# A change to a kernel

A Trainium2 kernel in Tile for eight cores. Each change is traced through the code before it is run; then its result is given, and at the end why.

## The inputs

From the reference program:

~~~python
kernel_name = 'mk_seq_postln_d1_jaxref_r4_a786d5'
_drawn_inputs = setup_float32
def setup_float32(seed: int=0):
    np.random.seed(seed)
    _w = jnp.asarray
    def _L0_attn_setup():
        import jax, jax.numpy as jnp
        import numpy as np
        B, N, E, H = (2, 512, 256, 16)
        D = E // H
        LN_EPS = 1e-05
        key = jax.random.key(0)
        k1, k2 = jax.random.split(key)
        x = jax.random.normal(k1, (B, N, E), dtype=jnp.float32)
        gamma = jnp.ones((E,), dtype=jnp.float32)
        beta = jnp.zeros((E,), dtype=jnp.float32)
        w_qkv = jax.random.normal(k2, (3 * E, E), dtype=jnp.float32) * E ** (-0.5)
        return {'x': x, 'gamma': gamma, 'beta': beta, 'w_qkv': w_qkv}
    _L0_attn_in = _L0_attn_setup()
    def _L0_ffn_setup():
        import jax, jax.numpy as jnp
        import numpy as np
        D_IN, D_HID = (256, 1024)
        def _ternary(key, shape):
            return jax.random.randint(key, shape, -1, 2).astype(jnp.float32)
        def _tlin(x, w, s):
            return jnp.einsum('bsi,oi->bso', x, w) * s
        key = jax.random.key(0)
        ks = jax.random.split(key, 12)
        inv = lambda fan: 1.0 / np.sqrt(fan).astype(np.float32)
        return {'x': jax.random.normal(ks[0], (4, 512, D_IN), dtype=jnp.float32), 'w1_w': _ternary(ks[1], (D_HID, D_IN)), 'w1_s': jax.random.uniform(ks[2], (D_HID,), dtype=jnp.float32) * inv(D_IN), 'w2_w': _ternary(ks[3], (D_HID, D_IN)), 'w2_s': jax.random.uniform(ks[4], (D_HID,), dtype=jnp.float32) * inv(D_IN), 'h1_w': _ternary(ks[5], (D_HID, D_HID)), 'h1_s': jax.random.uniform(ks[6], (D_HID,), dtype=jnp.float32) * inv(D_HID), 'h2_w': _ternary(ks[7], (D_HID, D_HID)), 'h2_s': jax.random.uniform(ks[8], (D_HID,), dtype=jnp.float32) * inv(D_HID), 'w3_w': _ternary(ks[9], (D_IN, D_HID)), 'w3_s': jax.random.uniform(ks[10], (D_IN,), dtype=jnp.float32) * inv(D_HID)}
    _L0_ffn_in = _L0_ffn_setup()
    _d = {'L0_attn_x': _L0_attn_in['x'], 'L0_attn_gamma': _L0_attn_in['gamma'], 'L0_attn_beta': _L0_attn_in['beta'], 'L0_attn_w_qkv': _L0_attn_in['w_qkv'], 'L0_ffn_w1_w': _L0_ffn_in['w1_w'], 'L0_ffn_w1_s': _L0_ffn_in['w1_s'], 'L0_ffn_w2_w': _L0_ffn_in['w2_w'], 'L0_ffn_w2_s': _L0_ffn_in['w2_s'], 'L0_ffn_h1_w': _L0_ffn_in['h1_w'], 'L0_ffn_h1_s': _L0_ffn_in['h1_s'], 'L0_ffn_h2_w': _L0_ffn_in['h2_w'], 'L0_ffn_h2_s': _L0_ffn_in['h2_s'], 'L0_ffn_w3_w': _L0_ffn_in['w3_w'], 'L0_ffn_w3_s': _L0_ffn_in['w3_s']}
    _x0 = _d['L0_attn_x']
    _d['L0_attn_x'] = jax.random.normal(jax.random.fold_in(jax.random.key(0), 1), (1, 4096, 256), dtype=_x0.dtype)
    del _x0
    return _d
def setup_float32(seed=0):
    import zlib
    import numpy as np
    out = dict(_drawn_inputs(seed))
    spreads = {'L0_attn_gamma': (1.0, 0.2), 'L0_attn_beta': (0.0, 0.1)}
    factors = {'L0_ffn_w1_w': 8.0,
     'L0_ffn_w1_s': 8.0,
     'L0_ffn_w2_w': 8.0,
     'L0_ffn_w2_s': 8.0,
     'L0_ffn_h1_w': 8.0,
     'L0_ffn_h1_s': 8.0,
     'L0_ffn_h2_w': 8.0,
     'L0_ffn_h2_s': 8.0,
     'L0_ffn_w3_w': 8.0,
     'L0_ffn_w3_s': 8.0}
    for name, (base, spread) in spreads.items():
        noise = np.random.default_rng([zlib.crc32(name.encode()), seed]).standard_normal(out[name].shape)
        drawn = base * np.exp(spread * noise) if base else spread * noise
        out[name] = jnp.asarray(drawn.astype(out[name].dtype))
    for name, factor in factors.items():
        out[name] = (out[name] * factor).astype(out[name].dtype)
    return out
def setup_inputs():
    return {k: jnp.asarray(v).astype(jnp.bfloat16) for k, v in setup_float32(0).items()}
~~~

## The kernel

This version passes the check below.

~~~python
from collections import deque
import concourse.bass as bass
import concourse.tile as tile
from concourse import mybir
ACT = mybir.ActivationFunctionType
ALU = mybir.AluOpType
AX = mybir.AxisListType
BF = mybir.dt.bfloat16
F32 = mybir.dt.float32
I32 = mybir.dt.int32
N, E, HID = 4096, 256, 1024
NCH = 8
CH = 512
LIMIT = 64.0
GROUP = [list(range(8))]
ALL = ("core_a", "core_b", "hbm")
WCOL = {"w1": 0, "w2": 256, "h1": 512, "h2": 1536, "w3": 2560}
WTOT = 2816
WORDER = ("w1", "w2", "h1", "h2")
def input_shard_spec():
    spec = {}
    for n in ("w1", "w2", "h1", "h2"):
        spec[f"L0_ffn_{n}_w"] = (ALL, None)
        spec[f"L0_ffn_{n}_s"] = (ALL,)
    spec["L0_ffn_w3_w"] = (None, ALL)
    return spec
def _rsqrt(nc, pool, out, var, eps, n, tag):
    shape = [128, n]
    v = pool.tile(shape, F32, name=f"rv_{tag}", tag=f"rv{n}")
    sh = pool.tile(shape, I32, name=f"rs_{tag}", tag=f"rs{n}")
    y = pool.tile(shape, F32, name=f"ry_{tag}", tag=f"ry{n}")
    t = pool.tile(shape, F32, name=f"rt_{tag}", tag=f"rt{n}")
    a = pool.tile(shape, F32, name=f"ra_{tag}", tag=f"ra{n}")
    nc.vector.tensor_scalar_add(v[:], var, eps)
    nc.vector.tensor_scalar(sh[:], v[:].bitcast(I32), 1, None, op0=ALU.logical_shift_right)
    nc.vector.tensor_scalar(y[:].bitcast(I32), sh[:], -1.0, float(0x5F3759DF), op0=ALU.mult, op1=ALU.add)
    if n == 1:
        nc.vector.scalar_tensor_tensor(t[:], y[:], y[:], v[:], op0=ALU.mult, op1=ALU.mult)
    else:
        nc.vector.tensor_mul(a[:], y[:], y[:])
        nc.vector.tensor_mul(t[:], a[:], v[:])
    nc.vector.tensor_scalar(a[:], t[:], 0.375, -1.25, op0=ALU.mult, op1=ALU.add)
    nc.vector.tensor_mul(a[:], a[:], t[:])
    nc.vector.scalar_tensor_tensor(out, a[:], 1.875, y[:], op0=ALU.add, op1=ALU.mult)
class Clock:
    def __init__(self):
        self.t = 0.0
        self.due = []
        self.tasks = deque()
        self.hold = 0.0
    def later(self, ns, fn):
        self.due.append((self.t + ns, fn))
    def tick(self, dt, budget):
        now = [d for d in self.due if d[0] <= self.t]
        self.due = [d for d in self.due if d[0] > self.t]
        for _, fn in now:
            fn()
        while self.tasks and self.t >= self.hold and self.tasks[0][0] <= budget:
            cost, fn, hold = self.tasks.popleft()
            self.hold = self.t + hold
            budget -= cost
            fn()
        self.t += dt
def kernel(tc, ins, outs):
    nc = tc.nc
    x = ins["L0_attn_x"][0]
    out = outs[0][0]
    pid = nc.sync.partition_id()
    with (
        tc.sbuf_pool(name="const", bufs=1) as const,
        tc.sbuf_pool(name="big", bufs=1) as big,
        tc.sbuf_pool(name="work", bufs=2) as work,
        tc.sbuf_pool(name="pp", bufs=8) as pp,
        tc.sbuf_pool(name="small", bufs=2) as small,
        tc.psum_pool(name="ps_s", bufs=3) as ps_s,
        tc.psum_pool(name="ps_o", bufs=1) as ps_o,
        tc.psum_pool(name="ps_m", bufs=1) as ps_m,
    ):
        xn = [big.tile([128, 8, 2, 128], BF, name=f"xn{b}") for b in range(4)]
        x1p = [big.tile([128, 8, 32], BF, name=f"x1p{b}") for b in range(4)]
        wall = big.tile([128, 8, WTOT], BF, name="wall")
        x1q = [big.tile([128, 8, 32], BF, name=f"x1q{b}") for b in range(4)]
        peaks = big.tile([1, 8, 16], F32, name="peaks")
        shared = [t[:] for t in xn] + [t[:] for t in x1p] + [t[:] for t in x1q] + [wall[:], peaks[:]]
        with (
            tc.manual_schedule(engines={mybir.EngineType.PE, mybir.EngineType.Activation, mybir.EngineType.DVE, mybir.EngineType.Pool}),
            tc.collective(replica_groups=GROUP, shared_outs=shared, sems=18) as cc,
        ):
            body(tc, nc, ins, x, out, pid, const, big, work, pp, small, ps_s, ps_o, ps_m, cc,
                 xn, x1p, x1q, peaks, wall)
def body(tc, nc, ins, x, out, pid, const, big, work, pp, small, ps_s, ps_o, ps_m, cc, xn, x1p, x1q, peaks, wall):
    sems = list(cc.sems)
    def bank(pattern=None, n=512, dt=F32, **kw):
        v = ps_m.tile([128, 512 if dt is F32 else 1024], dt, name="m", tag="m")[:, 0:n]
        return v.rearrange(pattern, **kw) if pattern else v
    def slot(pattern=None, n=512, dt=F32, **kw):
        v = ps_s.tile([128, 512 if dt is F32 else 1024], dt, name="sl", tag="s")[:, 0:n]
        return v.rearrange(pattern, **kw) if pattern else v
    def broadcast(dst, src, **kw):
        sem = sems.pop(0)
        inc = cc.remote_dma_broadcast_einops(dst, src, remote_sem=sem, **kw)
        cc.wait_inc(sem, inc, acquire=[dst])
    xres = big.tile([128, 4, E], BF, name="xres")
    def load_rows(b):
        nc.sync.dma_start(out=xres[:, b, :], in_=x[bass.ds(pid * 128 + 1024 * b, 128), :])
    gb = const.tile([4, 128], BF, name="gb")
    nc.scalar.dma_start(out=gb[0:2, :], in_=ins["L0_attn_gamma"].rearrange("(a b) -> a b", a=2))
    nc.scalar.dma_start(out=gb[2:4, :], in_=ins["L0_attn_beta"].rearrange("(a b) -> a b", a=2))
    load_rows(0)
    wq = const.tile([96, E], BF, name="wq")
    nc.sync.dma_start(
        out=wq[:], in_=ins["L0_attn_w_qkv"].rearrange("(a r) c -> a r c", a=3)[:, bass.ds(pid * 32, 32), :])
    for b in range(1, 4):
        load_rows(b)
    wraw = big.tile([128, WTOT], BF, name="wraw")
    sc = const.tile([128, 6], BF, name="sc")
    for i, n in enumerate(("h1", "h2", "w1", "w2")):
        k = WORDER.index(n)
        nc.scalar.dma_start(out=sc[:, k : k + 1], in_=ins[f"L0_ffn_{n}_s"].rearrange("(p o) -> p o", o=1))
        src = ins[f"L0_ffn_{n}_w"]
        w = src.shape[1]
        eng = nc.scalar if i == 0 else nc.sync
        eng.dma_start(out=wraw[:, WCOL[n] : WCOL[n] + w], in_=src[:, :])
    nc.sync.dma_start(out=wraw[:, 2560:2816].rearrange("p (a h) -> p a h", a=2),
                      in_=ins["L0_ffn_w3_w"].rearrange("(a p) h -> p a h", a=2))
    nc.sync.dma_start(out=sc[:, 4:6], in_=ins["L0_ffn_w3_s"].rearrange("(a p) -> p a", a=2))
    ident = const.tile([128, 128], BF, name="ident")
    nc.gpsimd.memset(ident[:], 1.0)
    nc.gpsimd.affine_select(out=ident[:], in_=ident[:], pattern=[[-1, 128]], base=0, channel_multiplier=1,
                            compare_op=ALU.is_equal, fill=0.0)
    wqk = const.tile([128, 2, 2, 2, 2, 32], BF, name="wqk")
    nc.gpsimd.memset(wqk[:], 0.0)
    V = big.tile([128, 32, 2, 32], BF, name="V")
    nc.gpsimd.memset(V[:], 0.0)
    nc.gpsimd.memset(V[:, :, :, 16:17], 1.0)
    QT = big.tile([128, N], BF, name="QT")
    KT = big.tile([128, N], BF, name="KT")
    gbT = const.tile([128, 4], F32, name="gbT")
    wv = const.tile([128, 2, 32], BF, name="wv")
    def norm_rows(bs, tag):
        n = len(bs)
        st = small.tile([128, n, 6], F32, name=f"st_{tag}")
        mv = small.tile([128, n, 2], F32, name=f"mv_{tag}")
        rs = small.tile([128, n], F32, name=f"rs_{tag}")
        z = work.tile([128, n, E], BF, name=f"z_{tag}")
        for i, b in enumerate(bs):
            nc.vector.bn_stats(st[:, i, :], xres[:, b, :])
            nc.vector.bn_aggr(mv[:, i, :], st[:, i, :])
        yield
        _rsqrt(nc, small, rs[:], mv[:, :, 1], 1e-5, n, tag)
        for i, b in enumerate(bs):
            nc.vector.tensor_scalar(z[:, i, :], xres[:, b, :], mv[:, i, 0:1], rs[:, i : i + 1],
                                    op0=ALU.subtract, op1=ALU.mult)
        yield z
    def send_rows(z, i, b, place):
        tp = place("p (k q) -> p k q", 256, BF, k=2)
        for kt in range(2):
            nc.tensor.transpose(tp[:, kt, :], z[:, i, 128 * kt : 128 * kt + 128], ident[:])
        xo = work.tile([128, 2, 128], BF, name="xo", bufs=4)
        nc.vector.tensor_scalar(xo[:, 0, :], tp[:, 0, :], gbT[:, 0:1], gbT[:, 2:3], op0=ALU.mult, op1=ALU.add)
        nc.vector.tensor_scalar(xo[:, 1, :], tp[:, 1, :], gbT[:, 1:2], gbT[:, 3:4], op0=ALU.mult, op1=ALU.add)
        broadcast(xn[b][:].rearrange("p r k q -> p r (k q)"), xo[:].rearrange("p k q -> p (k q)"),
                  repeat="R p f -> S p R f")
    scf = const.tile([128, 6], F32, name="scf")
    wpk = work.tile([128, WTOT], BF, name="wpk", bufs=1)
    def scale_weights():
        nc.scalar.activation(scf[:], sc[:], ACT.Copy)
        for i, (lo, hi) in enumerate(((0, 256), (256, 512), (512, 1536), (1536, 2560), (2560, 2688), (2688, 2816))):
            nc.scalar.activation(wraw[:, lo:hi], wraw[:, lo:hi], ACT.Copy, scale=scf[:, i : i + 1])
    def flip_weights(c, place, act):
        n = min(8, 22 - c)
        tp = place("p (a b) -> p a b", 128 * n, BF, a=n)
        for i in range(n):
            nc.tensor.transpose(tp[:, i, :], wraw[:, 128 * (c + i) : 128 * (c + i) + 128], ident[:])
        if act:
            nc.scalar.activation(wpk[:, 128 * c : 128 * (c + n)], tp.rearrange("p a b -> p (a b)"), ACT.Copy)
        else:
            nc.vector.tensor_copy(wpk[:, 128 * c : 128 * (c + n)], tp.rearrange("p a b -> p (a b)"))
        if c == 16:
            broadcast(wall[:], wpk[:], repeat="R p f -> S p R f")
    def qk_part(j, a, place, act):
        b, jj = divmod(j, 2)
        pj = place()
        for kt in range(2):
            nc.tensor.matmul(pj.rearrange("p (r q) -> p r q", r=4), wqk[:, a, kt].rearrange("p a h d -> p (a h d)"),
                             xn[b][:, 4 * jj : 4 * jj + 4, kt, :], start=kt == 0, stop=kt == 1)
        d = (QT, KT)[a][:, CH * j : CH * j + CH]
        if a == 0 and act:
            nc.scalar.activation(d, pj, ACT.Copy)
        elif a == 0:
            nc.vector.tensor_copy(d, pj)
        elif act:
            nc.scalar.activation(d, pj, ACT.Identity, bias=kbias[:])
        else:
            nc.vector.tensor_scalar(d, pj, kbias[:], None, op0=ALU.add)
    def v_part(js, place):
        n = 4 * len(js)
        pv = place("p (t f) -> p t f", 32 * n, t=n)
        for i in range(n):
            b, t = divmod(4 * js[0] + i, 8)
            for kt in range(2):
                nc.tensor.matmul(pv[:, i, :], xn[b][:, t, kt, :], wv[:, kt, :], start=kt == 0, stop=kt == 1)
        nc.vector.tensor_copy(V[:, 4 * js[0] : 4 * js[0] + n, :, 0:16], pv.rearrange("p t (h d) -> p t h d", h=2))
    gbp = slot(None, 4, BF)
    nc.tensor.transpose(gbp, gb[:], ident[0:4, 0:4])
    nc.scalar.activation(gbT[:], gbp, ACT.Copy)
    wp = slot("p (k q) -> p k q", 192, BF, k=2)
    for kt in range(2):
        nc.tensor.transpose(wp[:, kt, :], wq[:, 128 * kt : 128 * kt + 128], ident[0:96, 0:96])
    for a in range(2):
        for kt in range(2):
            nc.scalar.activation(
                wqk[:, a, kt, :, :, 0:16],
                wp[:, kt, 32 * a : 32 * a + 32].rearrange("p (o h d) -> p o h d", o=1, h=2)
                .broadcast_to([128, 2, 2, 16]), ACT.Copy, scale=0.25 if a == 0 else 1.0)
    nc.scalar.activation(wv[:], wp[:, :, 64:96], ACT.Copy)
    r0, r1, r23 = norm_rows([0], "a"), norm_rows([1], "b"), norm_rows([2, 3], "c")
    next(r0)
    z0 = next(r0)
    kbias = const.tile([128, 1], F32, name="kbias")
    sel = const.tile([128, 64], BF, name="sel")
    next(r1)
    send_rows(z0, 0, 0, slot)
    scale_weights()
    z1 = next(r1)
    nc.vector.tensor_reduce(kbias[:], ident[:, 16::32], axis=AX.X, op=ALU.add)
    nc.vector.tensor_add(sel[:], ident[:, 0:64], ident[:, 64:128])
    send_rows(z1, 0, 1, slot)
    next(r23)
    def lows(j, a):
        return [max(0, 128 * (2 * a + par - 4 * j)) for par in range(2)]
    def spare_p(par):
        return sqs[1][:, :, CH * par : CH * par + CH]
    def scores(j, a, again=None):
        sts = []
        for par in range(2):
            kt = 2 * a + par
            lo = max(0, 128 * (kt - 4 * j))
            s = ps_s.tile([128, 2, CH], F32, name="s")
            for h in range(2):
                g = 32 * (2 * par + h)
                nc.tensor.matmul(s[:, h, lo:], KT[g : g + 32, 128 * kt : 128 * kt + 128],
                                 QT[g : g + 32, CH * j + lo : CH * j + CH], start=True, stop=True)
            sts.append((s, kt, lo))
        ps = []
        for par in range(2):
            s, kt, lo = sts[par]
            if again is None:
                p = pp.tile([128, 2, CH], BF, name="p")
            else:
                p = again[par][0] if again else spare_p(par)
            nc.scalar.activation(p[:, :, lo:], s[:, :, lo:], ACT.Exp)
            alo = lo
            if kt >= 4 * j:
                nc.gpsimd.affine_select(out=p[:, :, lo : lo + 128], in_=p[:, :, lo : lo + 128],
                                        pattern=[[0, 2], [1, 128]], base=0, channel_multiplier=-1,
                                        compare_op=ALU.is_ge, fill=0.0)
                if a == 0 and lo > 0:
                    nc.gpsimd.memset(p[:, :, 0:lo], 0.0)
                    alo = 0
            ps.append((p, kt, alo))
        return ps
    def values(op, j, a, ps):
        for par in range(2):
            p, kt, alo = ps[par]
            for h in range(2):
                g = 32 * (2 * par + h)
                nc.tensor.matmul(op[g : g + 32, alo:], V[:, kt, h, :], p[:, h, alo:],
                                 start=a == 0, stop=a == 2 * j + 1)
    def collect(op):
        ot = work.tile([128, CH], BF, name="ot")
        nc.vector.tensor_copy(ot[:], op[:])
        return ot
    def divide(j, ot, at, place):
        on = place("p (t h d) -> p t h d", 256, t=4, h=2)
        for t in range(4):
            nc.tensor.matmul(on[:, t].rearrange("p h d -> p (h d)"), ot[:, 128 * t : 128 * t + 128], sel[:],
                             start=True, stop=True)
        rc = small.tile([128, 4, 2, 1], F32, name="rc")
        nc.vector.reciprocal(rc[:], on[:, :, :, 16:17])
        jj = j % 2
        nc.vector.tensor_mul(at[:, 4 * jj : 4 * jj + 4], on[:, :, :, 0:16], rc[:].broadcast_to([128, 4, 2, 16]))
    def exchange(b, at, dst):
        broadcast(dst[b][:], at[:].rearrange("p t h d -> p t (h d)"), rearrange="R p S f -> S p R f")
    def layernorm(srcs, dsts, tag):
        n = len(srcs)
        st = small.tile([128, n, 6], F32, name=f"st_{tag}")
        mv = small.tile([128, n, 2], F32, name=f"mv_{tag}")
        rs = small.tile([128, n], F32, name=f"rs_{tag}")
        for i in range(n):
            nc.vector.bn_stats(st[:, i, :], srcs[i])
            nc.vector.bn_aggr(mv[:, i, :], st[:, i, :])
        _rsqrt(nc, small, rs[:], mv[:, :, 1], 1e-5, n, tag)
        for i in range(n):
            nc.vector.tensor_scalar(dsts[i], srcs[i], mv[:, i, 0:1], rs[:, i : i + 1],
                                    op0=ALU.subtract, op1=ALU.mult)
    x1 = [big.tile([128, E], BF, name=f"x1_{b}") for b in range(4)]
    def ln1(bs, tag):
        r1 = work.tile([128, len(bs), E], F32, name=f"r1_{tag}", tag=f"r1_{len(bs)}", bufs=1)
        for i, b in enumerate(bs):
            nc.vector.tensor_add(r1[:, i, :], xres[:, b, :], x1p[b][:].rearrange("p r f -> p (r f)"))
        layernorm([r1[:, i, :] for i in range(len(bs))], [x1[b][:] for b in bs], f"l1{tag}")
    def wcol(n, m, kt):
        c = WCOL[n] + 128 * kt
        return wall[:, m, c : c + 128]
    pre = big.tile([128, 8, 384], F32, name="pre")
    ha = big.tile([128, 8, 384], BF, name="ha")
    hb = big.tile([128, 8, 384], BF, name="hb")
    hc = ha
    def early(bs, lo):
        nb = len(bs)
        T = 128 * nb
        tg = f"e{lo}"
        cs = slice(lo, lo + T)
        x1T = work.tile([128, 2, T], BF, name=f"x1T_{tg}", bufs=1)
        us = work.tile([128, 8, 256], F32, name=f"us_{tg}", tag="us", bufs=1)[:, :, 0:T]
        gs = work.tile([128, 8, 256], BF, name=f"gs_{tg}", tag="gs", bufs=1)[:, :, 0:T]
        th = work.tile([128, 8, 256], F32, name=f"th_{tg}", tag="th", bufs=1)[:, :, 0:T]
        def flip():
            tp = bank("p (k q) -> p k q", 2 * T, BF, k=2)
            for i, b in enumerate(bs):
                for kt in range(2):
                    nc.tensor.transpose(tp[:, kt, 128 * i : 128 * i + 128], x1[b][:, 128 * kt : 128 * kt + 128],
                                        ident[:])
            nc.vector.tensor_copy(x1T[:], tp)
        def gate(m):
            nc.scalar.activation(th[:, m, :], us[:, m, :], ACT.Tanh)
            clock.later(2600, lambda: gated(m))
        def gated(m):
            nc.vector.scalar_tensor_tensor(us[:, m, :], th[:, m, :], 1.0, us[:, m, :], op0=ALU.add, op1=ALU.mult)
            nc.vector.tensor_mul(ha[:, m, cs], us[:, m, :], gs[:, m, :])
        def layer1(m0):
            k = 3 - nb
            pa = bank("p (i m t) -> p i m t", i=2, m=k)
            for i, n in enumerate(("w1", "w2")):
                for m in range(k):
                    for kt in range(2):
                        nc.tensor.matmul(pa[:, i, m, :], wcol(n, m0 + m, kt), x1T[:, kt, :],
                                         start=kt == 0, stop=kt == 1)
            nc.vector.tensor_scalar_mul(us[:, m0 : m0 + k, :], pa[:, 0], 0.5)
            nc.vector.tensor_copy(gs[:, m0 : m0 + k, :], pa[:, 1])
            if (m0 + k) % (6 - 2 * nb) == 0:
                m = slice(m0 + k - (6 - 2 * nb), m0 + k)
                clock.later(700, lambda: gate(m))
        step = 3 - nb
        tasks = [(200, flip, 1100)]
        tasks += [(430, lambda m=m: layer1(m), 1500) for m in range(0, 8, step)]
        return tasks + hidden("h1", ha, lo, nb)
    def hidden(n, src, lo, nb, place=None):
        T = 128 * nb
        k = 3 - nb
        def group(m0):
            ph = (place or bank)("p (m t) -> p m t", k * T, m=k)
            for m in range(k):
                for kt in range(8):
                    nc.tensor.matmul(ph[:, m, :], wcol(n, m0 + m, kt), src[:, kt, lo : lo + T],
                                     start=kt == 0, stop=kt == 7)
            nc.vector.tensor_copy(pre[:, m0 : m0 + k, lo : lo + T], ph)
        return [(850, lambda m=m: group(m), 1500) for m in range(0, 8, k)]
    def gelu(dst, cols):
        for c in cols:
            nc.scalar.activation(dst[:, :, c], pre[:, :, c], ACT.Gelu)
    ys = big.tile([128, 4, E], BF, name="ys")
    r2 = big.tile([128, 4, E], F32, name="r2")
    ov = out.rearrange("(b r p) c -> p b r c", b=4, r=8)
    def last_mm(src, lo):
        py = slot(None, 256)
        for kt in range(8):
            nc.tensor.matmul(py, src[:, kt, lo : lo + 128], wall[:, kt, WCOL["w3"] : WCOL["w3"] + 256],
                             start=kt == 0, stop=kt == 7)
        return py
    def outputs(bs, tag):
        layernorm([r2[:, b, :] for b in bs], [ys[:, b, :] for b in bs], f"l2{tag}")
        for b in bs:
            ya = xn[b][:].rearrange("p r k q -> p r (k q)")
            broadcast(ya, ys[:, b, :], repeat="R p f -> S p R f")
            for hf in range(2):
                eng = nc.scalar if hf and len(bs) == 1 else nc.sync
                eng.dma_start(out=ov[:, b, 4 * hf : 4 * hf + 4, :], in_=ya[:, 4 * hf : 4 * hf + 4, :])
    def gated_pair(g, x1T, place, dst):
        ug = place("p (i m t) -> p i m t", i=2, m=2)
        for i, n in enumerate(("w1", "w2")):
            for m in range(2):
                for kt in range(2):
                    nc.tensor.matmul(ug[:, i, m, :], wcol(n, 2 * g + m, kt), x1T[:, kt, :],
                                     start=kt == 0, stop=kt == 1)
        th = work.tile([128, 2, 128], F32, name="th_t")
        nc.scalar.activation(th[:], ug[:, 0], ACT.Tanh, scale=0.5)
        q = work.tile([128, 2, 128], F32, name="q_t")
        nc.vector.scalar_tensor_tensor(q[:], th[:], 1.0, ug[:, 0], op0=ALU.add, op1=ALU.mult)
        nc.vector.scalar_tensor_tensor(dst, ug[:, 1], 0.5, q[:], op0=ALU.mult, op1=ALU.mult)
    def tail(early_src):
        ln1([3], "t")
        tp = ps_o.tile([128, 1024], BF, name="tpt", tag="op")[:, 0:256].rearrange("p (k q) -> p k q", k=2)
        for kt in range(2):
            nc.tensor.transpose(tp[:, kt, :], x1[3][:, 128 * kt : 128 * kt + 128], ident[:])
        x1T = work.tile([128, 2, 128], BF, name="x1T_t", bufs=1)
        nc.vector.tensor_copy(x1T[:], tp)
        pys = [last_mm(early_src, 0)]
        ta = [big.tile([128, 2, 128], BF, name=f"ta{g}") for g in range(4)]
        for g in range(4):
            gated_pair(g, x1T, bank if g == 2 else slot, ta[g][:])
        src = [ta[kt // 2][:, kt % 2, :] for kt in range(8)]
        pys.append(last_mm(early_src, 128))
        for b in range(2):
            nc.vector.tensor_add(r2[:, b, :], pys[b], x1[b][:])
        for n in ("h1", "h2"):
            dst = [big.tile([128, 3, 128], BF, name=f"t{n}{g}") for g in range(3)]
            for g in range(3):
                k = min(3, 8 - 3 * g)
                ph = slot("p (m t) -> p m t", 128 * k, m=k)
                for m in range(k):
                    for kt in range(8):
                        nc.tensor.matmul(ph[:, m, :], wcol(n, 3 * g + m, kt), src[kt], start=kt == 0, stop=kt == 7)
                nc.scalar.activation(dst[g][:, 0:k, :], ph, ACT.Gelu)
            src = [dst[kt // 3][:, kt % 3, :] for kt in range(8)]
            if n == "h1":
                nc.vector.tensor_add(r2[:, 2, :], last_mm(early_src, 256), x1[2][:])
                outputs([0, 1, 2], "e")
        py = slot(None, 256)
        for kt in range(8):
            nc.tensor.matmul(py, src[kt], wall[:, kt, WCOL["w3"] : WCOL["w3"] + 256], start=kt == 0, stop=kt == 7)
        nc.vector.tensor_add(r2[:, 3, :], py, x1[3][:])
        outputs([3], "t")
    gsel = const.tile([128, 32], BF, name="gsel")
    nc.gpsimd.memset(gsel[:], 0.0)
    for h in range(2):
        nc.gpsimd.memset(gsel[32 * h : 32 * h + 16, h : h + 1], 1.0)
    peak = const.tile([128, 4, 4], F32, name="peak")
    qpk = const.tile([32, 4, 2, 4], F32, name="qpk")
    kpk = const.tile([32, 4, 2, 4], F32, name="kpk")
    kmx = const.tile([32, 32], F32, name="kmx")
    worst = const.tile([32, 32], F32, name="worst")
    nc.gpsimd.memset(worst[:], 0.0)
    worstT = const.tile([32, 32], F32, name="worstT")
    sqs = [big.tile([128, 2, 1024], BF, name=f"sq{i}") for i in range(2)]
    flag = const.tile([1, 1], I32, name="flag")
    mine = const.tile([1, 16], F32, name="mine")
    known = []
    pieces = {}
    def squares(p):
        def piece():
            if pieces[p]:
                a, hf = pieces[p].pop(0)
                t = (QT, KT)[a][:, 1024 * p + CH * hf : 1024 * p + CH * hf + CH]
                nc.gpsimd.tensor_tensor(sqs[p % 2][:, a, CH * hf : CH * hf + CH], t, t, op=ALU.mult)
        pieces[p] = [(a, hf) for a in range(2) for hf in range(2)]
        for n in range(4):
            clock.later(1900 * n, piece)
    def norms(p):
        if p not in pieces:
            squares(p)
        while pieces[p]:
            a, hf = pieces[p].pop(0)
            t = (QT, KT)[a][:, 1024 * p + CH * hf : 1024 * p + CH * hf + CH]
            nc.gpsimd.tensor_tensor(sqs[p % 2][:, a, CH * hf : CH * hf + CH], t, t, op=ALU.mult)
        ps = bank("p (t q) -> p t q", t=4)
        for g in range(4):
            nc.tensor.matmul(ps[32 * g : 32 * g + 32].rearrange("p t q -> p (t q)"), gsel[:],
                             sqs[p % 2][:, g % 2, CH * (g // 2) : CH * (g // 2) + CH], start=True, stop=True)
        nc.vector.tensor_reduce(peak[:, p, :], ps, axis=AX.X, op=ALU.max)
        known.append(p)
        if len(known) == 4:
            clock.later(1500, raise_flag)
    def raise_flag():
        for hf in range(2):
            nc.vector.tensor_copy(qpk[:, :, hf, :], peak[64 * hf : 64 * hf + 32])
            nc.vector.tensor_copy(kpk[:, :, hf, :], peak[64 * hf + 32 : 64 * hf + 64])
        kf, qf = kpk[:].rearrange("p a b c -> p (a b c)"), qpk[:].rearrange("p a b c -> p (a b c)")
        nc.vector.tensor_tensor_scan(kmx[:], kf, kf, 0.0, op0=ALU.max, op1=ALU.max)
        nc.vector.tensor_mul(kmx[:], kmx[:], qf)
        nc.vector.tensor_reduce(worst[:, 0:1], kmx[:], axis=AX.X, op=ALU.max)
        nc.vector.transpose(worstT[:], worst[:])
        nc.vector.tensor_reduce(kmx[0:1, 0:1], worstT[0:1, :], axis=AX.X, op=ALU.max)
        nc.vector.tensor_copy(mine[:], kmx[0:1, 0:1].broadcast_to([1, 16]))
        broadcast(peaks[:], mine[:], repeat="R p f -> S p R f")
        clock.later(8000, judge)
    def judge():
        nc.vector.tensor_reduce(kmx[0:1, 0:1], peaks[:].rearrange("p r f -> p (r f)"), axis=AX.X, op=ALU.max)
        nc.vector.tensor_scalar(flag[:], kmx[0:1, 0:1], LIMIT * LIMIT, None, op0=ALU.is_gt)
        known.append("flag")
    def row_maxima(j):
        mx = work.tile([128, 4, 2, NCH], F32, name="mx", bufs=1)
        for t in range(4):
            q = slice(CH * j + 128 * t, CH * j + 128 * t + 128)
            for kb in range(j + 1):
                s = ps_s.tile([128, 2, CH], F32, name="s")
                for h in range(2):
                    nc.tensor.matmul(s[:, h, :], QT[32 * h : 32 * h + 32, q],
                                     KT[32 * h : 32 * h + 32, CH * kb : CH * kb + CH], start=True, stop=True)
                if kb < j:
                    nc.vector.tensor_reduce(mx[:, t, :, kb], s[:], axis=AX.X, op=ALU.max)
                else:
                    cv = sqs[0][:].bitcast(F32)
                    nc.vector.tensor_copy(cv, s[:])
                    nc.gpsimd.affine_select(out=cv, in_=cv, pattern=[[0, 2], [-1, CH]], base=128 * t,
                                            channel_multiplier=1, compare_op=ALU.is_ge, fill=-3.0e38)
                    nc.vector.tensor_reduce(mx[:, t, :, kb], cv, axis=AX.X, op=ALU.max)
        mm = work.tile([128, 4, 1, 2], F32, name="mm", bufs=1)
        nc.vector.tensor_reduce(mm[:, :, 0, :], mx[:, :, :, 0 : j + 1], axis=AX.X, op=ALU.max)
        mn = work.tile([128, 4, 2, 2, 32], BF, name="mn", bufs=1)
        nc.vector.memset(mn[:], 0.0)
        nc.vector.tensor_scalar_mul(mn[:, :, :, :, 16], mm[:].broadcast_to([128, 4, 2, 2]), -1.0)
        tp = bank("p (t q) -> p t q", 512, BF, t=4)
        for t in range(4):
            nc.tensor.transpose(tp[:, t, :], mn[:, t].rearrange("p a h d -> p (a h d)"), ident[:])
        d = QT[:, CH * j : CH * j + CH]
        nc.vector.tensor_add(d, d, tp.rearrange("p t q -> p (t q)"))
    def again(b):
        ln1([b], f"r{b}")
        cs = slice(128 * b, 128 * b + 128)
        tp = bank("p (k q) -> p k q", 256, BF, k=2)
        for kt in range(2):
            nc.tensor.transpose(tp[:, kt, :], x1[b][:, 128 * kt : 128 * kt + 128], ident[:])
        x1T = work.tile([128, 2, 128], BF, name="x1T_t", bufs=1)
        nc.vector.tensor_copy(x1T[:], tp)
        for g in range(4):
            gated_pair(g, x1T, slot, ha[:, 2 * g : 2 * g + 2, cs])
        for n, src, dst in (("h1", ha, hb), ("h2", hb, pre)):
            for g in range(2):
                ph = slot("p (m t) -> p m t", m=4)
                for m in range(4):
                    for kt in range(8):
                        nc.tensor.matmul(ph[:, m, :], wcol(n, 4 * g + m, kt), src[:, kt, cs], start=kt == 0, stop=kt == 7)
                if n == "h1":
                    nc.scalar.activation(dst[:, 4 * g : 4 * g + 4, cs], ph, ACT.Gelu)
                else:
                    nc.vector.tensor_copy(dst[:, 4 * g : 4 * g + 4, cs], ph)
    def guard():
        while "flag" not in known:
            if clock.tasks:
                clock.tasks.popleft()[1]()
            else:
                clock.due.pop(0)[1]()
        high = nc.values_load(flag[0:1, 0:1], min_val=0, max_val=1)
        with tc.If(high > 0, preferred_fallthrough_block=True):
            for j in range(NCH):
                row_maxima(j)
            for j in range(NCH):
                op = ps_o.tile([128, CH], F32, name="op", tag="op")
                for a in range(2 * j + 2):
                    values(op, j, a, scores(j, a, ()))
                divide(j, collect(op), ats[j // 2], bank)
            for b in range(4):
                exchange(b, ats[b], x1q)
            for b in range(4):
                nc.vector.tensor_copy(x1p[b][:], x1q[b][:])
            for b in range(3):
                again(b)
    clock = Clock()
    qk_part(0, 0, slot, True)
    qk_part(0, 1, slot, True)
    v_part([0, 1], bank)
    qk_part(1, 0, slot, False)
    ready = {0: scores(0, 0)}
    qk_part(1, 1, bank, False)
    z23 = next(r23)
    steps = [(j, a) for j in range(NCH) for a in range(2 * j + 2)]
    left = {}
    clock.hold = 2400
    for j in range(2, NCH):
        left[j] = [(430, lambda j=j: qk_part(j, 0, bank, False), 1300),
                   (430, lambda j=j: qk_part(j, 1, bank, False), 1300)]
        if j % 2 == 0:
            left[j].append((430, lambda j=j: v_part([j, j + 1], bank), 1000))
        if j < 6:
            clock.tasks.extend(left[j])
        if j == 2:
            for i in range(2):
                clock.tasks.append((210, lambda i=i: send_rows(z23, i, i + 2, bank), 1000))
        if j == 3:
            for c in (0, 8, 16):
                clock.tasks.append((450, lambda c=c: flip_weights(c, bank, False), 1300))
            clock.tasks.append((0, lambda: squares(0), 0))
            clock.tasks.append((0, lambda: clock.later(7600, lambda: squares(1)), 0))
    peaks_of = [(430, lambda p=p: norms(p), 1500) for p in range(4)]
    clock.tasks.extend(peaks_of[:2])
    def start_early():
        e = early([0, 1], 0)
        clock.tasks.extend(e[:9] + [(0, lambda: squares(2), 0)] + left[6] + left[7] + [(0, lambda: squares(3), 0)] + e[9:])
    def start_next():
        e = early([2], 256)
        rest = list(clock.tasks)
        clock.tasks.clear()
        def first_gelu():
            clock.later(600, lambda: gelu(hb, (slice(0, 256), slice(256, 384))))
        clock.tasks.extend(e[:5] + rest + e[5:] + [(0, first_gelu, 1500)] + peaks_of[2:])
        clock.tasks.extend(hidden("h2", hb, 0, 2))
        clock.tasks.extend(hidden("h2", hb, 256, 1))
    ops = {}
    ats = [big.tile([128, 8, 2, 16], BF, name=f"at{b}") for b in range(4)]
    def finish(j, ot, place):
        divide(j, ot, ats[j // 2], place)
        if j % 2:
            exchange(j // 2, ats[j // 2], x1p)
    def act_ns(n):
        j, a = steps[n]
        return sum((2 * (CH - lo) + 61) / 1.2 for lo in lows(j, a))
    LAG = 2
    held = []
    def retire(n, last=False):
        j, a = steps[n]
        if a == 0:
            ops[j] = ps_o.tile([128, CH], F32, name="op", tag="op")
        values(ops[j], j, a, ready.pop(n))
        if a == 2 * j + 1:
            ot = collect(ops[j])
            if not last:
                clock.later(900, lambda: finish(j, ot, bank))
            return ot
    for n in range(len(steps)):
        if n >= LAG:
            retire(n - LAG)
        dt = act_ns(n) / 2
        clock.tick(dt, min(450, dt / 2))
        if n + 1 < len(steps):
            j, a = steps[n + 1]
            if a == 0:
                while any(t in clock.tasks for t in left.get(j, ())):
                    clock.tasks.popleft()[1]()
            if (j, a) == (4, 3):
                ln1([0, 1], "e0")
                clock.later(3600, start_early)
            if (j, a) == (6, 4):
                ln1([2], "e2")
                clock.later(3000, start_next)
            ready[n + 1] = scores(j, a)
        clock.tick(dt, 900 if dt > 350 else 0)
    for n in range(len(steps) - LAG, len(steps)):
        ot = retire(n, True)
    finish(NCH - 1, ot, slot)
    guard()
    while clock.tasks or clock.due:
        clock.hold = 0
        clock.tick(1e6, 1e9)
    gelu(hc, (slice(0, 384),))
    tail(hc)
~~~

## The check

Each version is built for the chip and then run in the instruction-level simulator with its race detector on. The run must end, and the outputs must be finite and agree with the reference within bounds. A version can fail by a data race, a semaphore race, a deadlock, NaN or inf, wrong values, a read of memory that it has not written, or a refusal by the build. The simulator fills memory that was never written with NaN and refuses most reads of bytes that still belong to an earlier tile. Tile gives a tile its slot at its first write; tiles of one tag take their slots in the order in which the code first writes them, while other ready work may be reordered; a deadlock over slots is found when the kernel is built. The race detector takes semaphore waits and drains, with what follows from them, as order. Queue order serves between TensorE's matmuls and transposes, except in the row-tile case below; on another engine it does not order a compute instruction's write after an earlier compute instruction's read, whatever the distance. It also counts as data races, when nothing orders them, two engines on one PSUM bank and 32-partition quadrant, reads included; two matmuls from different row tiles of one tiling mode into one bank and quadrant; and two Pool instructions in which different Q7 cores both read or both write the same 16 partitions, the cores being counted from each operand's start partition. A wait on an engine's compute instruction covers its earlier compute instructions. Most reads of SBUF or PSUM bytes last written under another tensor's name are refused, padding included.

## Change 1, to the kernel above

~~~diff
--- before.py
+++ after.py
@@ -42,12 +42,20 @@
     nc.vector.tensor_scalar(a[:], t[:], 0.375, -1.25, op0=ALU.mult, op1=ALU.add)
     nc.vector.tensor_mul(a[:], a[:], t[:])
     nc.vector.scalar_tensor_tensor(out, a[:], 1.875, y[:], op0=ALU.add, op1=ALU.mult)
+class Once:
+    def __init__(self, fn):
+        self.fn = fn
+    def __call__(self):
+        fn, self.fn = self.fn, None
+        if fn:
+            fn()
 class Clock:
     def __init__(self):
         self.t = 0.0
         self.due = []
         self.tasks = deque()
         self.hold = 0.0
+        self.extra = 0.0
     def later(self, ns, fn):
         self.due.append((self.t + ns, fn))
     def tick(self, dt, budget):
@@ -61,6 +69,9 @@
             budget -= cost
             fn()
         self.t += dt
+        while self.extra > 0:
+            self.extra -= 900
+            self.tick(900, 900)
 def kernel(tc, ins, outs):
     nc = tc.nc
     x = ins["L0_attn_x"][0]
@@ -316,6 +327,7 @@
         us = work.tile([128, 8, 256], F32, name=f"us_{tg}", tag="us", bufs=1)[:, :, 0:T]
         gs = work.tile([128, 8, 256], BF, name=f"gs_{tg}", tag="gs", bufs=1)[:, :, 0:T]
         th = work.tile([128, 8, 256], F32, name=f"th_{tg}", tag="th", bufs=1)[:, :, 0:T]
+        gates = []
         def flip():
             tp = bank("p (k q) -> p k q", 2 * T, BF, k=2)
             for i, b in enumerate(bs):
@@ -325,7 +337,8 @@
             nc.vector.tensor_copy(x1T[:], tp)
         def gate(m):
             nc.scalar.activation(th[:, m, :], us[:, m, :], ACT.Tanh)
-            clock.later(2600, lambda: gated(m))
+            gates.append(Once(lambda: gated(m)))
+            clock.later(2600, gates[-1])
         def gated(m):
             nc.vector.scalar_tensor_tensor(us[:, m, :], th[:, m, :], 1.0, us[:, m, :], op0=ALU.add, op1=ALU.mult)
             nc.vector.tensor_mul(ha[:, m, cs], us[:, m, :], gs[:, m, :])
@@ -341,16 +354,19 @@
             nc.vector.tensor_copy(gs[:, m0 : m0 + k, :], pa[:, 1])
             if (m0 + k) % (6 - 2 * nb) == 0:
                 m = slice(m0 + k - (6 - 2 * nb), m0 + k)
-                clock.later(700, lambda: gate(m))
+                gates.append(Once(lambda: gate(m)))
+                clock.later(700, gates[-1])
         step = 3 - nb
         tasks = [(200, flip, 1100)]
         tasks += [(430, lambda m=m: layer1(m), 1500) for m in range(0, 8, step)]
-        return tasks + hidden("h1", ha, lo, nb)
-    def hidden(n, src, lo, nb, place=None):
+        return tasks + hidden("h1", ha, lo, nb, gates)
+    def hidden(n, src, lo, nb, before):
         T = 128 * nb
         k = 3 - nb
         def group(m0):
-            ph = (place or bank)("p (m t) -> p m t", k * T, m=k)
+            for fn in before:
+                fn()
+            ph = bank("p (m t) -> p m t", k * T, m=k)
             for m in range(k):
                 for kt in range(8):
                     nc.tensor.matmul(ph[:, m, :], wcol(n, m0 + m, kt), src[:, kt, lo : lo + T],
@@ -401,8 +417,8 @@
         for g in range(4):
             gated_pair(g, x1T, bank if g == 2 else slot, ta[g][:])
         src = [ta[kt // 2][:, kt % 2, :] for kt in range(8)]
-        pys.append(last_mm(early_src, 128))
-        for b in range(2):
+        pys += [last_mm(early_src, 128), last_mm(early_src, 256)]
+        for b in range(3):
             nc.vector.tensor_add(r2[:, b, :], pys[b], x1[b][:])
         for n in ("h1", "h2"):
             dst = [big.tile([128, 3, 128], BF, name=f"t{n}{g}") for g in range(3)]
@@ -415,7 +431,6 @@
                 nc.scalar.activation(dst[g][:, 0:k, :], ph, ACT.Gelu)
             src = [dst[kt // 3][:, kt % 3, :] for kt in range(8)]
             if n == "h1":
-                nc.vector.tensor_add(r2[:, 2, :], last_mm(early_src, 256), x1[2][:])
                 outputs([0, 1, 2], "e")
         py = slot(None, 256)
         for kt in range(8):
@@ -563,7 +578,7 @@
                    (430, lambda j=j: qk_part(j, 1, bank, False), 1300)]
         if j % 2 == 0:
             left[j].append((430, lambda j=j: v_part([j, j + 1], bank), 1000))
-        if j < 6:
+        if j < 7:
             clock.tasks.extend(left[j])
         if j == 2:
             for i in range(2):
@@ -574,19 +589,24 @@
             clock.tasks.append((0, lambda: squares(0), 0))
             clock.tasks.append((0, lambda: clock.later(7600, lambda: squares(1)), 0))
     peaks_of = [(430, lambda p=p: norms(p), 1500) for p in range(4)]
-    clock.tasks.extend(peaks_of[:2])
     def start_early():
         e = early([0, 1], 0)
-        clock.tasks.extend(e[:9] + [(0, lambda: squares(2), 0)] + left[6] + left[7] + [(0, lambda: squares(3), 0)] + e[9:])
+        clock.tasks.extend(e[:9] + peaks_of[:1] + [(0, lambda: squares(2), 0)] + left[7] + peaks_of[1:2]
+                           + [(0, lambda: squares(3), 0)] + e[9:])
     def start_next():
         e = early([2], 256)
         rest = list(clock.tasks)
         clock.tasks.clear()
         def first_gelu():
-            clock.later(600, lambda: gelu(hb, (slice(0, 256), slice(256, 384))))
+            clock.later(600, fire)
+        def activate():
+            gelu(hb, (slice(0, 256), slice(256, 384)))
+            clock.extra = 5200
+        fire = Once(activate)
+        e[4] = e[4][:2] + (max(1500, 6000 - 1860 * len(rest)),)
         clock.tasks.extend(e[:5] + rest + e[5:] + [(0, first_gelu, 1500)] + peaks_of[2:])
-        clock.tasks.extend(hidden("h2", hb, 0, 2))
-        clock.tasks.extend(hidden("h2", hb, 256, 1))
+        clock.tasks.extend(hidden("h2", hb, 0, 2, [fire]))
+        clock.tasks.extend(hidden("h2", hb, 256, 1, [fire]))
     ops = {}
     ats = [big.tile([128, 8, 2, 16], BF, name=f"at{b}") for b in range(4)]
     def finish(j, ot, place):
~~~

### Trace

1. The diff, hunk by hunk.
 - `Once`: a callable that runs its function at most once.
 - `Clock`: gains `extra`. After `self.t += dt`, `tick` runs further ticks of 900 while `extra > 0`.
 - `early`: wraps `gate` and `gated` in `Once`, keeps them in `gates` and passes that list to `hidden`. Buffers `us`, `gs`, `th`, `ha`.
 - `hidden`: `place` goes, `before` comes; each `group` first calls every function in `before`. Tag `m`, buffer `pre`.
 - `tail`: `last_mm(early_src, 256)` and its add into `r2[:, 2, :]` move ahead of h1. Tag `s`.
 - Task order: `left[6]` joins the initial queue; norms 0 and 1 move into `start_early`, around `left[7]`. Buffers `sqs`, `QT`, `KT`, `V`, `peak`.
 - `start_next`: `fire` wraps the first Gelu and sets `clock.extra = 5200`; the hold of `e[4]` becomes variable; h2 groups get `[fire]`.

2. Python of `tick`. From `extra` = 5200 the values are 4300, 3400, 2500, 1600, 700, -200: six ticks. Each nested `tick` meets the same `while`, so the recursion goes six deep and every outer loop then sees -200. The nested ticks start after the popped task has returned, so no task is cut in half. `e[4][:2] + (..,)` is again a three-tuple. For `early([2])` the list is flip, four `layer1` (step 2) and four groups, so `e[4]` is the last `layer1`. This terminates and keeps its types.

3. Do gates get their right arguments? `m = slice(...)` is assigned after the `for m in range(k)` loop, and each `layer1` call has its own closure, so `lambda: gate(m)` sees the slice. `for fn in before: fn()` walks a list to which `gate` appends; Python's iteration reaches the appended `gated` too. When the clock later calls the same `Once`, `self.fn` is None and nothing repeats. Before the first h1 matmul reads `ha[:, kt, lo:lo+T]`, all eight m have therefore been written. No unwritten read arises from a late clock.

4. `us`, `gs`, `th` have one slot per tag. Could the second `early` write `us` on VectorE ahead of the first's `gated`, which would close a cycle over the slot? A whole step costs 2·1085/1.2 ≈ 1808 ns; j takes 3616j + 2337.
 - j=4 starts at 31044. `(4, 3)` is met in the middle of step (4,2), t ≈ 35564. `start_early` is due at 39164 and runs in the tick at about 39180.
 - j=6 starts at 68262; `(6, 4)` is met at about 74590, and `start_next` runs near 78206.
 - Earlier queue: left[2] 3, sends 2, left[3] 2, flips 3, left[4] 3, left[5] 2, left[6] 3, hence 18 paced tasks at roughly 1808 ns from 2400: empty near 36000, before 39180.
 - Flip at 39180, then eight `layer1` at about 1808 each: the last near 53300; its gate comes 700 later and `gated` 2600 after that, below 60000.
 The second `early` writes `us` after 78206, so all accessors of the first tiles stand earlier in the program. The margin is above 18 µs.

5. Was the old drain at `(6, 0)` needed for that? It used to pop `e[:9]` because `left[6]` lay behind it. Now `left[6]` precedes them and that forcing is gone, but step 4's times do not rest on it. At `(7, 0)`, near 92000, the loop tests `left[7]`, which was queued at 39180 behind flip, eight `layer1` and norm 0: run by about 63000. KT and QT of j=6 and j=7 are thus written before the scores that read them. `left[6]` reads `xn[3]`, whose `send_rows` stands after `left[2]`, ahead in the same queue.

6. `sqs` has two halves. `squares(0)` and `squares(1)` run in the early queue, the latter 7600 later. The new order is norms 0, `squares(2)`, left[7], norms 1, `squares(3)`. So `sqs[0]` is overwritten only after norm 0's matmuls, and `sqs[1]` only after norm 1's. `squares(3)` reads columns 3072 to 4095, j=6 and 7, both already emitted. `norms` itself finishes unfinished pieces. Tile sees each Pool write against the TensorE reads; the Pool operands start at partition 0. The value of `peak` is unchanged.

7. Can `fire` run before `pre` is complete? At 78206 `rest` holds the remaining h1 groups of blocks 0 and 1. The queue is `e[:5] + rest + e[5:]`, then `first_gelu`, norms 2 and 3, then h2. `fire` is reachable only from `first_gelu`'s timer or an h2 group, all behind every h1 group. First h2 group: `fire` emits the two Gelu calls into `hb` if the timer has not, then matmuls read `hb`. Later groups find None. Under `guard`, tasks are popped in the same order, so the guarantee holds there too; `extra` is merely left for the closing ticks. The h2 copies overwrite `pre` after the Gelu reads in program order, and Tile adds the cross-engine wait.

8. `tail` and the three slots of tag `s`, two banks each (six, plus one each for `op` and `m`: eight). `pys[0]` holds A. g=0 takes B, g=1 C, g=2 the `m` bank, g=3 whichever of B and C is free. Then `last_mm` 128 and 256 take the other two. Each of those waits on Tanh and VectorE reads of `gated_pair`, all emitted earlier; neither waits on the adds. The question is whether three held slots block h1: its first `slot` needs an add to finish, and `for b in range(3)` emits all three adds before it. VectorE and TensorE orders agree, so no cycle forms. Each add reads one PSUM and one SBUF input, within the Trainium skill's PSUM rule of at most one PSUM tensor input.

9. `r2[:, 2, :]` is written before `outputs([0, 1, 2], "e")`; `hc` columns 256 to 384 come from `gelu(hc, ...)` before `tail`. The broadcasts remain 14 on the main path and 4 under `If`: 18 of `sems=18`. Writes into peers' `xn` still follow `ln1([3])`, which waits for every core's last exchange.

10. Extra ticks may emit `finish`, `raise_flag` or `judge` earlier relative to scores. Each runs whole, and `judge` still follows the broadcast and its wait. PE waiting on the Gelu cannot cycle, since the ScalarE Gelu depends only on earlier copies into `pre`.

11. Weighing: the riskiest new access is the second `early`'s write to `us` now that the `(6, 0)` drain no longer forces the first; the timing of step 4 closes it. Next is the third held slot in `tail`, closed by `for b in range(3)` before h1. No fault survives; the forecast is a pass.

Verdict before the run: it passes the check (chance of passing: 88 in 100).

### Result

The version passed the check.

## Why change 1 passed

A near version read memory that it had not written, or went out of bounds:

~~~text
concourse.bass_interp.WorkerFailure: Worker process crashed during simulation: 1 (exit code 1), 2 (exit code 1), 3 (exit code 1), 4 (exit code 1), 5 (exit code 1), 6 (exit code 1), 7 (exit code 1), 8 (exit code 1)
Worker 1 raised RuntimeError: Attempt to read data for sbuf tensor ha_264 (id: 65) accessed memory that's uninitialized
(The other workers' errors are in this exception's `raised`, and on stderr.)
~~~

From that version to this one:

~~~diff
--- before.py
+++ after.py
@@ -43,4 +43,11 @@
     nc.vector.tensor_mul(a[:], a[:], t[:])
     nc.vector.scalar_tensor_tensor(out, a[:], 1.875, y[:], op0=ALU.add, op1=ALU.mult)
+class Once:
+    def __init__(self, fn):
+        self.fn = fn
+    def __call__(self):
+        fn, self.fn = self.fn, None
+        if fn:
+            fn()
 class Clock:
     def __init__(self):
@@ -321,4 +328,5 @@
         gs = work.tile([128, 8, 256], BF, name=f"gs_{tg}", tag="gs", bufs=1)[:, :, 0:T]
         th = work.tile([128, 8, 256], F32, name=f"th_{tg}", tag="th", bufs=1)[:, :, 0:T]
+        gates = []
         def flip():
             tp = bank("p (k q) -> p k q", 2 * T, BF, k=2)
@@ -330,5 +338,6 @@
         def gate(m):
             nc.scalar.activation(th[:, m, :], us[:, m, :], ACT.Tanh)
-            clock.later(2600, lambda: gated(m))
+            gates.append(Once(lambda: gated(m)))
+            clock.later(2600, gates[-1])
         def gated(m):
             nc.vector.scalar_tensor_tensor(us[:, m, :], th[:, m, :], 1.0, us[:, m, :], op0=ALU.add, op1=ALU.mult)
@@ -346,14 +355,17 @@
             if (m0 + k) % (6 - 2 * nb) == 0:
                 m = slice(m0 + k - (6 - 2 * nb), m0 + k)
-                clock.later(700, lambda: gate(m))
+                gates.append(Once(lambda: gate(m)))
+                clock.later(700, gates[-1])
         step = 3 - nb
         tasks = [(200, flip, 1100)]
         tasks += [(430, lambda m=m: layer1(m), 1500) for m in range(0, 8, step)]
-        return tasks + hidden("h1", ha, lo, nb)
-    def hidden(n, src, lo, nb, place=None):
+        return tasks + hidden("h1", ha, lo, nb, gates)
+    def hidden(n, src, lo, nb, before):
         T = 128 * nb
         k = 3 - nb
         def group(m0):
-            ph = (place or bank)("p (m t) -> p m t", k * T, m=k)
+            for fn in before:
+                fn()
+            ph = bank("p (m t) -> p m t", k * T, m=k)
             for m in range(k):
                 for kt in range(8):
@@ -588,10 +600,12 @@
         def first_gelu():
             clock.later(600, fire)
-        def fire():
+        def activate():
             gelu(hb, (slice(0, 256), slice(256, 384)))
             clock.extra = 5200
+        fire = Once(activate)
+        e[4] = e[4][:2] + (max(1500, 6000 - 1860 * len(rest)),)
         clock.tasks.extend(e[:5] + rest + e[5:] + [(0, first_gelu, 1500)] + peaks_of[2:])
-        clock.tasks.extend(hidden("h2", hb, 0, 2))
-        clock.tasks.extend(hidden("h2", hb, 256, 1))
+        clock.tasks.extend(hidden("h2", hb, 0, 2, [fire]))
+        clock.tasks.extend(hidden("h2", hb, 256, 1, [fire]))
     ops = {}
     ats = [big.tile([128, 8, 2, 16], BF, name=f"at{b}") for b in range(4)]
~~~

The place most at risk is the h1 read of `ha` for block 2, columns 256 to 384. In `start_next` the queue is `e[:5] + rest + e[5:]`, and block 2's last `gated` trails its last `layer1` by 700 + 2600 plus tick rounding.

By hand count of the clock (not run), the last `layer1` falls at 85449, `gate` at 86353 and `gated` at 89066. In the starting kernel one h1 group of blocks 0 and 1 was still in `rest` at 78216. It filled the gap, and block 2's first h1 group came in the 89066 tick, where due entries run before tasks. With `left[6]` (three tasks) moved forward and norms 0 and 1 (two tasks) put in, that last group runs at 76408, so `rest` is empty.

The near version then issues block 2's h1 group at 87257, before `gated` has written `ha`. Its message, a read of uninitialized `ha`, fits. It does not name the columns; by the count, block 2's are the only ones read before they are written.

Here `for fn in before: fn()` runs every pending `gate` and `gated` first, and the hold becomes `max(1500, 6000 - 1860 * len(rest))`, 6000 for an empty `rest`. By the same count that hold alone moves block 2's first h1 group to 91936, after `gated`; the list then finds nothing pending, and keeps the order whatever the times are. The deciding rule, program order of write before read, comes from the code and the message.

On a chip. No chip run of this version is shown, and a pass in the simulator leaves that open.

The trace in hindsight. Step 3 names the line that keeps the order: a group calls all `gates`, including those appended on the way, before its matmuls read `ha`.

Step 4 is off in "empty near 36000": the last of those tasks runs at 32855, which only widens its margin.

Step 5 is false in "It used to pop `e[:9]`": by the clock those tasks were issued by 53275 and `left[6]` by 58700, so the drain, at 67899, had nothing to pop.

Step 7 is false in "At 78206 `rest` holds the remaining h1 groups": recounted, the eighth ran at 76408 and `rest` is empty. That hid how live the risk was.

Step 11 is false in "the riskiest new access is the second `early`'s write to `us`"; the near version's failure was on `ha`.

The pass settles the slot and semaphore doubts of steps 4, 8 and 9 for the build and the simulator.

To carry over. When tasks paced by an emission clock are reordered, recount which tasks still stand between a delayed writer and its reader, and look for a line that forces the writer to be emitted first.
